# A change to a kernel

A Trainium2 kernel in raw Bass. Each change is traced through the code before it is run; then its result is given, and at the end why.

## The reference

~~~python
import numpy as np
import jax
import jax.numpy as jnp
def _softmax(x, axis=-1):
    return jax.nn.softmax(x, axis=axis)
def _gelu(x):
    return jax.nn.gelu(x, approximate=True)
def _silu(x):
    return jax.nn.silu(x)
def _sigmoid(x):
    return jax.nn.sigmoid(x)
def _layernorm(x, axis=-1, eps=1e-05):
    m = jnp.mean(x, axis=axis, keepdims=True)
    v = jnp.var(x, axis=axis, keepdims=True)
    return (x - m) / jnp.sqrt(v + eps)
def _scatter_add(tgt, idx, src, axis=0):
    return tgt.at[idx].add(src)
def _segment_sum(src, seg, n):
    return jax.ops.segment_sum(src, seg, n)
kernel_name = 'mk_adaln_d1_jaxref_r4_6c6e47'
def setup_inputs(seed: int=0):
    np.random.seed(seed)
    _w = jnp.asarray
    def _L0_attn_setup():
        import jax, jax.numpy as jnp
        import numpy as np
        D_MODEL = 256
        N_HEADS = 16
        HEAD_DIM = D_MODEL // N_HEADS
        NEG_INF = jnp.float32(-1e+30)
        def _alibi_causal_mask(S, dtype):
            q = jnp.arange(S)[:, None]
            k = jnp.arange(S)[None, :]
            return jnp.where(k <= q, -(q - k).astype(dtype), NEG_INF)
        key = jax.random.key(seed)
        ks = jax.random.split(key, 5)
        B, S, D = (4, 512, D_MODEL)
        scale = 1.0 / np.sqrt(D)
        x = jax.random.normal(ks[0], (B, S, D), dtype=jnp.float32)
        w_qkv = jax.random.normal(ks[1], (3 * D, D), dtype=jnp.float32) * scale
        b_qkv = jnp.zeros((3 * D,), dtype=jnp.float32)
        w_out = jax.random.normal(ks[2], (D, D), dtype=jnp.float32) * scale
        b_out = jnp.zeros((D,), dtype=jnp.float32)
        return {'x': x, 'w_qkv': w_qkv, 'b_qkv': b_qkv, 'w_out': w_out, 'b_out': b_out}
    _L0_attn_in = _L0_attn_setup()
    def _L0_ffn_setup():
        import jax, jax.numpy as jnp
        import numpy as np
        TOP_P = 0.3
        key = jax.random.key(seed)
        k1, k2, k3, k4 = jax.random.split(key, 4)
        B, S, D, H, E = (4, 1024, 256, 256, 8)
        x = jax.random.normal(k1, (B, S, D), dtype=jnp.float32)
        gate_W = jax.random.normal(k2, (E, D), dtype=jnp.float32) / np.float32(np.sqrt(D))
        expert_W = jax.random.normal(k3, (E, H, D), dtype=jnp.float32) / np.float32(np.sqrt(D))
        out_W = jax.random.normal(k4, (D, H), dtype=jnp.float32) / np.float32(np.sqrt(H))
        return {'x': x, 'gate_W': gate_W, 'expert_W': expert_W, 'out_W': out_W}
    _L0_ffn_in = _L0_ffn_setup()
    _L0_c = _w((lambda *s: np.random.randn(*s).astype(np.float32) * 0.05)(32, 256))
    _L0_wmod = _w((lambda *s: np.random.randn(*s).astype(np.float32) * 0.05)(256, 6 * 256) * 256 ** (-0.5))
    _d = {'L0_attn_x': _L0_attn_in['x'], 'L0_attn_w_qkv': _L0_attn_in['w_qkv'], 'L0_attn_b_qkv': _L0_attn_in['b_qkv'], 'L0_attn_w_out': _L0_attn_in['w_out'], 'L0_attn_b_out': _L0_attn_in['b_out'], 'L0_ffn_gate_W': _L0_ffn_in['gate_W'], 'L0_ffn_expert_W': _L0_ffn_in['expert_W'], 'L0_ffn_out_W': _L0_ffn_in['out_W'], 'L0_c': _L0_c, 'L0_wmod': _L0_wmod}
    _x0 = _d['L0_attn_x']
    _d['L0_attn_x'] = jax.random.normal(jax.random.fold_in(jax.random.key(seed), 1), (32, 512, 256), dtype=_x0.dtype)
    del _x0
    return _d
def reference(L0_attn_x, L0_attn_w_qkv, L0_attn_b_qkv, L0_attn_w_out, L0_attn_b_out, L0_ffn_gate_W, L0_ffn_expert_W, L0_ffn_out_W, L0_c, L0_wmod):
    def _L0_attn_ref(x, w_qkv, b_qkv, w_out, b_out):
        import jax, jax.numpy as jnp
        import numpy as np
        D_MODEL = 256
        N_HEADS = 16
        HEAD_DIM = D_MODEL // N_HEADS
        NEG_INF = jnp.float32(-1e+30)
        def _alibi_causal_mask(S, dtype):
            q = jnp.arange(S)[:, None]
            k = jnp.arange(S)[None, :]
            return jnp.where(k <= q, -(q - k).astype(dtype), NEG_INF)
        B, S, D = x.shape
        H, hd = (N_HEADS, HEAD_DIM)
        qkv = x @ w_qkv.T + b_qkv
        q, k, v = jnp.split(qkv, 3, axis=-1)
        q = q.reshape(B, S, H, hd).transpose(0, 2, 1, 3)
        k = k.reshape(B, S, H, hd).transpose(0, 2, 1, 3)
        v = v.reshape(B, S, H, hd).transpose(0, 2, 1, 3)
        scores = jnp.einsum('bhqd,bhkd->bhqk', q, k) / np.sqrt(hd)
        scores = scores + _alibi_causal_mask(S, scores.dtype)
        probs = jax.nn.softmax(scores, axis=-1)
        out = jnp.einsum('bhqk,bhkd->bhqd', probs, v)
        out = out.transpose(0, 2, 1, 3).reshape(B, S, D)
        return out @ w_out.T + b_out
    def _L0_ffn_ref(x, gate_W, expert_W, out_W):
        import jax, jax.numpy as jnp
        import numpy as np
        TOP_P = 0.3
        B, S, D = x.shape
        E = gate_W.shape[0]
        N = B * S
        p = jax.nn.softmax(jnp.einsum('bsd,ed->bse', x, gate_W), axis=-1).reshape(N, E)
        tpi = (p > TOP_P).astype(jnp.int32)
        cnt = jnp.sum(tpi[:, :, None] == jnp.arange(E)[None, None, :], axis=1)
        scale = cnt.astype(x.dtype) * p
        x2 = x.reshape(N, D)
        h = jnp.einsum('nd,ehd->neh', x2, expert_W)
        final = jnp.einsum('neh,ne->nh', h, scale)
        out = jnp.einsum('nh,dh->nd', final, out_W).reshape(B, S, D)
        return out
    x = L0_attn_x
    mod = (_silu(L0_c) @ L0_wmod).reshape(L0_c.shape[0], 6, 1, -1)
    sa, ca, ga, sb, cb, gb = (mod[:, 0], mod[:, 1], mod[:, 2], mod[:, 3], mod[:, 4], mod[:, 5])
    ga = (2 * (ga >= 0) - 1) * jnp.maximum(jnp.abs(ga), 0.25)
    gb = (2 * (gb >= 0) - 1) * jnp.maximum(jnp.abs(gb), 0.25)
    h = _layernorm(x, axis=-1) * (1 + ca) + sa
    x = x + ga * _L0_attn_ref(h, L0_attn_w_qkv, L0_attn_b_qkv, L0_attn_w_out, L0_attn_b_out)
    h = _layernorm(x, axis=-1) * (1 + cb) + sb
    x = x + gb * _L0_ffn_ref(h, L0_ffn_gate_W, L0_ffn_expert_W, L0_ffn_out_W)
    return x
_drawn_inputs = setup_inputs
def setup_inputs(seed=0):
    import zlib
    import numpy as np
    out = dict(_drawn_inputs(seed))
    spreads = {'L0_attn_b_qkv': (0.0, 0.294), 'L0_attn_b_out': (0.0, 0.32)}
    factors = {}
    for name, (base, spread) in spreads.items():
        noise = np.random.default_rng([zlib.crc32(name.encode()), seed]).standard_normal(out[name].shape)
        drawn = base * np.exp(spread * noise) if base else spread * noise
        out[name] = jnp.asarray(drawn.astype(out[name].dtype))
    for name, factor in factors.items():
        out[name] = (out[name] * factor).astype(out[name].dtype)
    return out
~~~

## The kernel

This version passes the check below. Parts that the changes do not touch are left out, as marked.

~~~python
from contextlib import ExitStack
import numpy as np
import concourse.bass as bass
from concourse import mybir
F32 = mybir.dt.float32
F16 = mybir.dt.float16
BF16 = mybir.dt.bfloat16
ALU = mybir.AluOpType
ACT = mybir.ActivationFunctionType
AX = mybir.AxisListType
P = 128
WS = 16.0
FS = 4 * WS * WS
QONE = 64.0
EPS = 1e-5
TOP_P = 0.3
SLOTS = 16
LOADS = 14
TURNED_AT, ROWS_AT, SET_DVE = 16, 24, 32
SET_PE = 2
STACK_DMAS = 10
def build(nc, x, w_qkv, b_qkv, w_out, b_out, gate_w, expert_w, out_w, cond, wmod,
          ident_d, mask_kq_d, mask_qk_d, kaug_d, out):
    NB, S, D = x.shape
    H, HD = 16, 16
    QT = S // P
    DC = D // P
    E = gate_w.shape[0]
    HP = H // 2
    assert (S, D, QT, DC) == (512, 256, 4, 2) and E == 8
    ctx = ExitStack()
    with ctx:
        def sb(name, shape, dt):
            return ctx.enter_context(nc.sbuf_tensor(name, shape, dt))
        def sem(name):
            return ctx.enter_context(nc.semaphore(name))
        def dram(name, shape, dt):
            return nc.dram_tensor(name, shape, dt, kind="Internal").ap()
        ps = ctx.enter_context(nc.psum_tensor("ps", [P, 8, 512], F32))
        ST, MX, PVB, MISC = 0, 3, 5, 6
        ident = sb("ident", [P, P], F32)
        identb = sb("identb", [P, P], BF16)
        mask_kq = sb("mask_kq", [P, P], BF16)
        mask_qk = sb("mask_qk", [P, P], BF16)
        wqkv_hi = sb("wqkv_hi", [P, DC, 3 * D], F16)
        wqkv_lo = sb("wqkv_lo", [P, DC, 3 * D], F16)
# ... lines 47 to 52 left out
        bqk = sb("bqk", [P, 4], F32)
        bv = sb("bv", [P, DC], F32)
        modT = sb("modT", [P, NB, 8], F32)
        zrow = sb("zrow", [2, 4 * S], F16)
        qs = sb("qs", [P, HP, S], F16)
        kz = sb("kz", [P, H, S], F16)
        prob = sb("prob", [P, 8, 10 * P], F32)
        va = sb("va", [P, QT, H, 32], F32)
# ... lines 61 to 63 left out
        xa = sb("xa", [P, QT, D], F32)
        xn_a = sb("xn_a", [P, QT, D], F32)
# ... lines 66 to 68 left out
        ve_a = sb("ve_a", [P, QT], F32)
        nm_a = sb("nm_a", [P, QT], F32)
        rs_a = sb("rs_a", [P, QT], F32)
# ... lines 72 to 88 left out
        x1 = sb("x1", [P, QT, D], F32)
        xn_c = sb("xn_c", [P, QT, D], F32)
# ... lines 91 to 93 left out
        ve_c = sb("ve_c", [P, QT], F32)
        nm_c = sb("nm_c", [P, QT], F32)
        rs_c = sb("rs_c", [P, QT], F32)
# ... lines 97 to 116 left out
        def lend(rows, *dims):
            size = int(np.prod(dims))
            got = spare[0:rows, taken[0]:taken[0] + size]
            taken[0] += size
            if len(dims) == 2:
                got = got.rearrange("p (a b) -> p a b", a=dims[0])
            if len(dims) == 3:
                got = got.rearrange("p (a b c) -> p a b c", a=dims[0], b=dims[1])
            return got
        wq_nat, wo_nat, ow_nat = lend(P, 6, D), lend(P, DC, D), lend(P, DC, D)
        ex_nat, g_nat, c_nat = lend(P, 2, DC, D), lend(E, D), lend(NB, D)
        wm_nat, b_raw, bo_bc = lend(P, DC, 6 * D), lend(P, 4), lend(NB, D)
        c_exp, c_silu, c_silu_t = lend(NB, D), lend(NB, D), lend(P, DC, NB)
        g_sgn, g_abs, mrow = lend(NB, 2 * D), lend(NB, 2 * D), lend(NB, 3 * D)
        ow_t = vst[:, 0:2, :]
        qk_d = dram("qk_d", [2, 2, 2, P, S], F16)
        negm_d = dram("negm_d", [4, 16, P], F16)
        ou_d = dram("ou_d", [4 * P, S], F32)
# ... lines 135 to 142 left out
        for name in ("ld_w", "set_dve", "set_pe", "set_act", "set_ready", "rows_stored", "kaug_loaded",
                     "xa_loaded", "moda_loaded", "lna_stats", "lna_aggr", "lna_ready", "rsa_ready", "xna_ready",
                     "ta_ready", "hfa_ready", "hha_ready", "hla_ready", "qk_ready", "qk_hi", "qk_lo",
                     "qk_stored0", "qk_stored1", "qk_stored2", "qk_stored3", "stack_loaded0", "stack_loaded1",
                     "v_ready", "v_evicted", "va_ready", "mx_ready", "mx_read", "mt_ready", "nm_ready",
                     "nm_stored", "aug_loaded", "st_ready", "exp_done", "pv_done", "ou_ready", "ou_stored",
                     "zc_loaded", "oc_loaded", "zr_ready", "rz_stored", "rz_loaded", "om_ready", "oh_ready",
                     "ol_ready", "out_ready", "ot_ready", "x1_ready", "xc_loaded", "ga_loaded", "xg_ready",
# ... lines 151 to 155 left out
        def wait(eng, name, value, passed=None):
            if isinstance(value, int) and value <= 0:
                return
            eng.wait_ge(s[name], value)
            if passed and not isinstance(value, int):
                eng.sem_inc(s[passed], 1)
        SIDE = {
            0: [("ta", 0, 1, 0), ("ta", 1, 1, 1)],
            2: [("qk", 0, 1, 0), ("mt", 1, 0, 1)],
            3: [("t2", 0, -2, 0), ("t2", 1, -2, 1)],
            4: [("qk", 1, 1, 0)],
            5: [("gate", 0, -2, 1)],
            6: [("moe", 0, -2, 0), ("mt", 2, 0, 1)],
            7: [("moe", 1, -2, 0)],
            8: [("qk", 2, 1, 1)],
            9: [("qk", 3, 1, 0)],
            10: [("moe", 2, -2, 1), ("mt", 3, 0, 0)],
            11: [("moe", 3, -2, 1)],
            12: [("v", 0, 1, 0)],
            13: [("v", 1, 1, 1)],
            14: [("out", 0, -1, 0), ("mt", 0, 1, 1)],
            15: [("out", 1, -1, 0)],
        }
        READ = {"ta": ("hha_ready", 2), "qk": ("qk_lo", 4), "mt": ("nm_ready", 4), "t2": ("hhc_ready", 2),
                "gate": ("gate_step", 8), "moe": ("zs_ready", 4), "v": ("v_evicted", 2), "out": ("ot_ready", 2)}
        def live(b):
            return not isinstance(b, int) or 0 <= b < NB
        def iterations(eng, one, first=-2):
            for i in range(first, 2):
                one(i)
            with eng.Fori(2, NB - 2) as i:
                one(i)
            for i in range(NB - 2, NB + 2):
                one(i)
        def side(i, t):
            for name, n, off, bank in SIDE.get(t, []):
                if live(i + off):
                    yield name, n, i + off, bank
# ... lines 194 to 202 left out
                    return None
            return None
        def max_at(i, t):
            return (i + 1, t - 10) if t >= 10 else (i, t + 6)
        PCOL = [0, 512, 1024, 896]
        CHUNK = [(0, 512, [0]), (512, 512, [1, 3]), (1024, 256, [2])]
        MPART = [[3], [2, 0], [1]]
        @block.sync
        def _(sp):
            n = [0]
            def ld(dst, src, **kw):
                sp.dma_start(dst, src, **kw).then_inc(s["ld_w"], 16)
                n[0] += 1
# ... lines 216 to 221 left out
            ld(g_nat, gate_w)
            ld(c_nat, cond)
            ld(wm_nat, wmod.rearrange("(k p) n -> p k n", p=P))
            ld(mask_kq[:], mask_kq_d)
            ld(mask_qk[:], mask_qk_d)
            ld(b_raw, b_qkv[0:2 * D].rearrange("(c p) -> p c", p=P), allow_slow_non_contiguous=True)
            ld(bv[:], b_qkv[2 * D:3 * D].rearrange("(c p) -> p c", p=P), allow_slow_non_contiguous=True)
            ld(bo_bc, b_out.rearrange("(o d) -> o d", o=1).broadcast_to([NB, D]))
            assert n[0] == LOADS, n[0]
            sp.wait_ge(s["set_ready"], 3)
            sp.dma_start(kz[0:3, :, :], kaug_d).then_inc(s["kaug_loaded"], 16)
            wait(sp, "set_dve", ROWS_AT, "passed_sp")
            sp.dma_start(rows_d, mrow).then_inc(s["rows_stored"], 16)
            sp.wait_ge(s["rows_stored"], 16)
            sp.wait_ge(s["kaug_loaded"], 16)
            wait(sp, "set_dve", SET_DVE, "passed_sp")
            wait(sp, "set_pe", SET_PE, "passed_sp")
            wait(sp, "set_ready", 3, "passed_sp")
            def load_a(b):
                wait(sp, "xna_ready", b * QT, "passed_sp")
                sp.dma_start(xa[:], x[b].rearrange("(t p) d -> p t d", p=P)).then_inc(s["xa_loaded"], 16)
                wait(sp, "hha_ready", b * 2, "passed_sp")
                sp.dma_start(mod_a[:], modT[:, b, 0:4]).then_inc(s["moda_loaded"], 16)
            def store_qk(b, n):
                wait(sp, "qk_lo", b * 4 + n + 1, "passed_sp")
                wait(sp, f"stack_loaded{n // 2}", b * STACK_DMAS * 16, "passed_sp")
                sp.dma_start(qk_d[n % 2, n // 2].rearrange("l p t -> p l t"), qk_st[:, n % 2]).then_inc(
                    s[f"qk_stored{n}"], 16)
            def load_stack(b, c):
                wait(sp, f"qk_stored{2 * c}", (b + 1) * 16, "passed_sp")
                wait(sp, f"qk_stored{2 * c + 1}", (b + 1) * 16, "passed_sp")
                wait(sp, "st_ready", b * 48 - 48 + 24 * (c + 1), "passed_sp")
                done = s[f"stack_loaded{c}"]
                pr = slice(4 * c, 4 * c + 4)
                sp.dma_start(qs[1:3, pr, :], zrow[:].rearrange("p (a t) -> p a t", a=4)).then_inc(done, 16)
                for r, part in enumerate((0, 0, 1)):
                    sp.dma_start(qs[32 * (r + 1):32 * (r + 2), pr, :],
                                 qk_d[0, c, part].rearrange("(a r) t -> r a t", a=4)).then_inc(done, 16)
                for r, part in enumerate((0, 1, 0)):
                    for j in range(2):
                        lo = 32 * (r + 1) + 16 * j
                        sp.dma_start(kz[lo:lo + 16, 8 * c + j:8 * c + 8:2, :],
                                     qk_d[1, c, part].rearrange("(a j r) t -> j r a t", a=4, j=2)[j]
                                     ).then_inc(done, 16)
            def store_negm(b, g):
                wait(sp, "nm_ready", b * 4 + g + 1, "passed_sp")
                wait(sp, "aug_loaded", (b * 4 + g) * 16, "passed_sp")
                sp.dma_start(negm_d[g], negm[:]).then_inc(s["nm_stored"], 16)
            def load_aug(b, g):
                wait(sp, "nm_stored", (b * 4 + g + 1) * 16, "passed_sp")
                sp.dma_start(qs[1:3, 2 * g:2 * g + 2, :],
# ... lines 273 to 307 left out
            def load_modc(b):
                wait(sp, "hhc_ready", b * 2, "passed_sp")
                sp.dma_start(mod_c[:], modT[:, b, 4:8]).then_inc(s["modc_loaded"], 16)
            def store_res(b):
                wait(sp, "res_ready", (b + 1) * 2, "passed_sp")
                sp.dma_start(out[b].rearrange("(t p) d -> p t d", p=P), res[:]).then_inc(s["res_stored"], 16)
            SP = {
                0: [(load_stack, 1, 0)],
                1: [(load_gb, None, -2)],
                2: [(load_c, None, -1), (store_negm, 1, 0)],
                3: [(load_aug, 1, 0), (load_a, None, 2)],
                4: [(store_qk, 0, 1), (store_ou, 3, -1)],
                5: [(load_ga, None, -1), (load_o, None, -1), (store_qk, 1, 1)],
                6: [(store_negm, 2, 0)],
                7: [(load_aug, 2, 0), (store_rz, None, -1)],
                8: [(load_stack, 0, 1), (load_rz, None, -1), (store_ou, 0, 0)],
                10: [(store_qk, 2, 1), (store_negm, 3, 0)],
                11: [(load_aug, 3, 0), (store_qk, 3, 1)],
                12: [(store_ou, 1, 0), (load_modc, None, -1)],
                13: [(store_res, None, -2)],
                14: [(store_negm, 0, 1)],
                15: [(load_aug, 0, 1)],
            }
            SP[0].append((store_ou, 2, -1))
            def one(i):
                for t in range(SLOTS):
                    for f, n, off in SP.get(t, []):
                        if live(i + off):
                            f(*([i + off] if n is None else [i + off, n]))
# ... lines 337 to 339 left out
        def _(pe):
# ... lines 341 to 368 left out
            for n, part in enumerate((2, 5)):
                for k in range(DC):
                    x_ = mm(ps[0:NB, 1, n * D:(n + 1) * D], c_silu_t[:, k, :],
                            wm_nat[:, k, part * D:(part + 1) * D], start=(k == 0), stop=(k == DC - 1))
            x_.then_inc(s["set_pe"], 1)
            pe.wait_ge(s["set_dve"], SET_DVE)
            pe.wait_ge(s["set_ready"], 3)
            pe.wait_ge(s["kaug_loaded"], 16)
            def products(dst, pairs, last_sem=None):
                for n, (a, b) in enumerate(pairs):
                    x_ = mm(dst, a, b, start=(n == 0), stop=(n == len(pairs) - 1))
# ... lines 380 to 444 left out
            def scores(b, h, n):
                if h % 4 == 0 and n == 0:
                    wait(pe, "aug_loaded", (b * 4 + h // 4 + 1) * 16)
                wait(pe, "exp_done", b * 48 + 3 * h + n - 2)
                col = 0
                for kt in CHUNK[n][2]:
                    w = (QT - kt) * P
                    mm(ps[:, ST + n, col:col + w], kz[:, h, kt * P:(kt + 1) * P], qs[:, h // 2, kt * P:],
                       start=True, stop=False)
                    x_ = mm(ps[:, ST + n, col:col + P], identb[:], mask_kq[:], start=False, stop=True)
                    col += w
                x_.then_inc(s["st_ready"], 1)
            def row_scores(b, h, n):
                if h % 8 == 0 and n == 0:
                    wait(pe, f"stack_loaded{h // 8}", (b + 1) * STACK_DMAS * 16)
                wait(pe, "mx_read", b * 48 + 3 * h + n - 1)
                bank = MX + (3 * h + n) % 2
                col = 0
                for qt in MPART[n]:
# ... lines 464 to 467 left out
                    col += w
                x_.then_inc(s["mx_ready"], 1)
            def weigh(b, g, kt):
                if kt == 0:
                    wait(pe, "exp_done", b * 48 + 12 * (g + 1))
                    wait(pe, "va_ready", b * 4 + g + 1)
                    wait(pe, "ou_ready", b * 4 + g)
                for j in range(4):
                    h = 4 * g + j
                    w = (QT - kt) * P
                    x_ = mm(ps[32 * j:32 * j + 32, PVB, kt * P:S], va[:, kt, h, :],
                            prob[:, h % 8, PCOL[kt]:PCOL[kt] + w], start=(kt == 0), stop=(kt == QT - 1))
                x_.then_inc(s["pv_done"], 1)
            def one(i):
                for t in range(SLOTS):
# ... lines 483 to 503 left out
        def _(act):
            act.wait_ge(s["ld_w"], LOADS * 16)
            nc.scalar.activation(c_exp, c_nat, ACT.Exp, scale=-1.0).then_inc(s["set_act"], 1)
            wait(act, "set_dve", SET_DVE)
            wait(act, "set_ready", 3)
            wait(act, "rows_stored", 16)
            def exp(b, h, n):
                if n == 0 and h % 4 == 0:
                    wait(act, "pv_done", b * 16 + h - 4)
                wait(act, "st_ready", b * 48 + 3 * h + n + 1)
                at, w, _ = CHUNK[n]
                nc.scalar.activation(prob[:, h % 8, at:at + w], ps[:, ST + n, 0:w], ACT.Exp,
                                     scale=1.0 / FS).then_inc(s["exp_done"], 1)
            def turned(b, n, bank, ready, mod, loaded, hf, hh, hf_sem, hh_sem, hl_sem, users):
                wait(act, ready, b * 2 + n + 1)
                wait(act, loaded, (b + 1) * 16)
                wait(act, hl_sem, b * 2)
                for name, per in users:
# ... lines 522 to 576 left out
            def one(i):
                for t in range(SLOTS):
# ... lines 579 to 585 left out
                        exp(i, t, 2)
                    for name, n, b, bank in side(i, t):
                        side_step(name, n, b, bank)
                    if t == 5 and live(i - 2):
                        gate_exp(i - 2)
                    if t == 11 and live(i - 1):
                        o_hi(i - 1)
            iterations(act, one)
        @block.vector
        def _(dve):
            v = nc.vector
            k = [0]
            def step(ins):
                k[0] += 1
                ins.then_inc(s["set_dve"], 1)
                dve.wait_ge(s["set_dve"], k[0])
# ... lines 602 to 608 left out
            def split(hi, lo, src):
                step(v.tensor_scalar(hi, src, WS, None, ALU.mult))
                step(v.scalar_tensor_tensor(lo, src, WS, hi, ALU.mult, ALU.subtract))
# ... lines 612 to 618 left out
                split(gw_hi[:, c, :], gw_lo[:, c, :], flat[:, (20 + c) * P:(20 + c) * P + E])
                step(v.tensor_copy(c_silu_t[:, c, :], flat[:, (22 + c) * P:(22 + c) * P + NB]))
            step(v.tensor_scalar(bqk[:], b_raw, WS, None, ALU.mult))
            assert k[0] == TURNED_AT, k[0]
            dve.wait_ge(s["set_pe"], 2)
            g = ps[0:NB, 1, :]
            step(v.tensor_scalar(g_sgn, g, 0.0, 2.0, ALU.is_ge, ALU.mult))
# ... lines 626 to 636 left out
            for c in range(DC):
                split(moe_hi[:, c, :], moe_lo[:, c, :], ps[:, 6 + c, :])
            assert k[0] == SET_DVE, k[0]
            dve.wait_ge(s["set_ready"], 3)
            dve.wait_ge(s["rows_stored"], 16)
            def stats(b, xt, st, mv, ve, nm, loaded, names, norm, rs):
                wait(dve, *loaded)
                wait(dve, norm, b * QT)
                s_st, s_ag, s_rdy = names
                for t in range(QT):
                    v.bn_stats(st[:, t, :], xt[:, t, :]).then_inc(s[s_st], 1)
                wait(dve, s_st, (b + 1) * QT, "passed_dve")
                for t in range(QT):
                    v.bn_aggr(mv[:, t, :], st[:, t, :]).then_inc(s[s_ag], 1)
                wait(dve, s_ag, (b + 1) * QT)
                wait(dve, rs, b)
                v.tensor_scalar(ve[:], mv[:, :, 1], EPS, None, ALU.add).then_inc(s[s_rdy], 1)
                v.tensor_scalar(nm[:], mv[:, :, 0], -1.0, None, ALU.mult).then_inc(s[s_rdy], 1)
# ... lines 655 to 684 left out
            def gates(b, src):
                N = 8
# ... lines 687 to 713 left out
            def maxima(b, h, n):
                g, j = h // 4, h % 4
                if n == 0 and j == 0:
                    wait(dve, "mt_ready", b * 4 + g - 3)
                wait(dve, "mx_ready", b * 48 + 3 * h + n + 1)
                bank = MX + (3 * h + n) % 2
                col = 0
                for qt in MPART[n]:
                    w = (qt + 1) * P
                    x_ = v.tensor_reduce(mxt[:, g, 4 * j + qt:4 * j + qt + 1], ps[:, bank, col:col + w], AX.X, ALU.max)
                    col += w
                x_.then_inc(s["mx_read"], 1)
            def invert(b):
                wait(dve, "zc_loaded", (b + 1) * 16)
                wait(dve, "rz_stored", b * 16)
                v.reciprocal(zr[:], zc[:]).then_inc(s["zr_ready"], 1)
            def normalise(b):
                wait(dve, "oc_loaded", (b + 1) * 32)
                wait(dve, "rz_loaded", (b + 1) * 32)
                wait(dve, "ol_ready", b * 2)
                v.tensor_tensor(om[:], oc[:], rz[:], ALU.mult).then_inc(s["om_ready"], 1)
# ... lines 735 to 740 left out
            def one(i):
                for t in range(SLOTS):
# ... lines 743 to 745 left out
                        maxima(bm, hm, 1)
                    for name, n, b, bank in side(i, t):
                        side_step(name, n, b, bank)
                    if t == 0 and live(i - 2):
                        stats(i - 2, x1, st_c, mv_c, ve_c, nm_c, ("x1_ready", (i - 2 + 1) * 2),
                              ("lnc_stats", "lnc_aggr", "lnc_ready"), "xnc_ready", "rsc_ready")
                    if t == 12 and live(i + 2):
                        stats(i + 2, xa, st_a, mv_a, ve_a, nm_a, ("xa_loaded", (i + 2 + 1) * 16),
                              ("lna_stats", "lna_aggr", "lna_ready"), "xna_ready", "rsa_ready")
                    if t == 7 and live(i - 1):
                        invert(i - 1)
                    if t == 11 and live(i - 1):
                        normalise(i - 1)
                        o_lo(i - 1)
                    if live(bm):
                        maxima(bm, hm, 2)
            iterations(dve, one)
        @block.gpsimd
        def _(pool):
# ... lines 765 to 768 left out
            q.memset(neg_half[:], -0.5)
            q.memset(zrow[:], 0.0).then_inc(s["set_ready"], 1)
            pool.wait_ge(s["set_ready"], 2)
            q.memset(qs[0:1, :, :], QONE).then_inc(s["set_ready"], 1)
            pool.wait_ge(s["set_ready"], 3)
            pool.wait_ge(s["rows_stored"], 16)
            wait(pool, "set_dve", SET_DVE, "passed_pool")
            wait(pool, "set_pe", SET_PE, "passed_pool")
            def norm(b, xt, xn, ve, nm, rs, ready, rs_sem, xn_sem, turned_sem):
                wait(pool, ready, (b + 1) * 2, "passed_pool")
                q.tensor_tensor(rs[:], ve[:], neg_half[:], ALU.pow).then_inc(s[rs_sem], 1)
                wait(pool, rs_sem, b + 1, "passed_pool")
                wait(pool, turned_sem, b * 2, "passed_pool")
                for t in range(QT):
                    q.tensor_scalar(xn[:, t, :], xt[:, t, :], nm[:, t:t + 1], rs[:, t:t + 1], ALU.add,
                                    ALU.mult).then_inc(s[xn_sem], 1)
            def spread(b, g):
                wait(pool, "v_evicted", (b + 1) * 2, "passed_pool")
                wait(pool, "pv_done", b * 16 - 4 * (3 - g), "passed_pool")
                q.tensor_scalar(va[:, :, 4 * g:4 * g + 4, 0:HD],
                                vst[:, :, 64 * g:64 * g + 64].rearrange("p t (h d) -> p t h d", h=4),
                                1.0, 0.0, ALU.mult, ALU.add).then_inc(s["va_ready"], 1)
            def add_bias(b):
                wait(pool, "xc_loaded", (b + 1) * 16, "passed_pool")
                wait(pool, "ga_loaded", (b + 1) * 16, "passed_pool")
                wait(pool, "x1_ready", b * 2, "passed_pool")
                q.tensor_tensor(xg[:], xc[:], ga_bc[:, 1:2, :].broadcast_to([P, QT, D]), ALU.add).then_inc(s["xg_ready"], 1)
            def residual(b, n):
                wait(pool, "ot_ready", b * 2 + n + 1, "passed_pool")
                wait(pool, "xg_ready", b + 1, "passed_pool")
                wait(pool, "lnc_stats", b * QT, "passed_pool")
                wait(pool, "xnc_ready", b * QT, "passed_pool")
                wait(pool, "res_ready", b * 2, "passed_pool")
                q.tensor_tensor(x1[:, 2 * n:2 * n + 2, :], ot[:, 2 * n:2 * n + 2, :], xg[:, 2 * n:2 * n + 2, :],
                                ALU.add).then_inc(s["x1_ready"], 1)
            def finish(b, n):
                wait(pool, "zs_ready", b * 4 + 2 * n + 2, "passed_pool")
                wait(pool, "gb_loaded", (b + 1) * 16, "passed_pool")
                wait(pool, "res_ready", b * 2, "passed_pool")
                t = slice(2 * n, 2 * n + 2)
                q.tensor_tensor(zg[:, t, :], zs[:, t, :], gb_bc[:].rearrange("p (o d) -> p o d", o=1).broadcast_to([P, 2, D]),
                                ALU.mult).then_inc(s["zg_ready"], 1)
                wait(pool, "zg_ready", b * 2 + n + 1, "passed_pool")
                wait(pool, "res_stored", b * 16, "passed_pool")
                q.tensor_tensor(res[:, t, :], zg[:, t, :], x1[:, t, :], ALU.add).then_inc(s["res_ready"], 1)
            def one(i):
                if live(i - 2):
                    norm(i - 2, x1, xn_c, ve_c, nm_c, rs_c, "lnc_ready", "rsc_ready", "xnc_ready", "t2_ready")
                if live(i):
                    for g in range(3):
                        spread(i, g)
                    spread(i, 3)
                if live(i - 2):
                    finish(i - 2, 0)
                if live(i - 1):
                    add_bias(i - 1)
                if live(i - 2):
                    finish(i - 2, 1)
                if live(i + 2):
                    norm(i + 2, xa, xn_a, ve_a, nm_a, rs_a, "lna_ready", "rsa_ready", "xna_ready", "ta_ready")
                if live(i - 1):
                    residual(i - 1, 0)
                    residual(i - 1, 1)
            iterations(pool, one)
_INS = ["L0_attn_x", "L0_attn_w_qkv", "L0_attn_b_qkv", "L0_attn_w_out", "L0_attn_b_out", "L0_ffn_gate_W",
        "L0_ffn_expert_W", "L0_ffn_out_W", "L0_c", "L0_wmod"]
def constants():
    import ml_dtypes
    at = np.arange(P)
    later = at[:, None] > at[None, :]
    kq = np.where(later, -1e30, 0.0).astype(ml_dtypes.bfloat16)
    aug = np.zeros((3, 16, 512), np.float16)
    aug[0] = np.arange(512) * (FS / QONE)
    aug[1, 0::2] = FS
    aug[2, 1::2] = FS
    return {"ident": np.eye(P, dtype=np.float32), "mask_kq": kq, "mask_qk": np.ascontiguousarray(kq.T), "kaug": aug}
def kernel(**inputs):
    import concourse.bacc as bacc
    from concourse.bass_utils import run_bass_kernel_spmd
# ... lines 848 to 850 left out
    args = [nc.dram_tensor(f"in_{name}", a.shape, mybir.dt.from_np(a.dtype), kind="ExternalInput").ap()
            for name, a in arrays.items()]
    shape = arrays["L0_attn_x"].shape
    out = nc.dram_tensor("out_0", shape, F32, kind="ExternalOutput").ap()
# ... lines 855 to 858 left out
~~~

## The check

Each version is built for the chip and then run in the instruction-level simulator with its race detector on. The run must end, and the outputs must be finite and agree with the reference within bounds. A version can fail by a data race, a semaphore race, a deadlock, NaN or inf, wrong values, a read of memory that it has not written, or a refusal by the build. The simulator fills memory that was never written with NaN and refuses most reads of bytes that still belong to an earlier tile. The race detector takes semaphore waits and drains, with what follows from them, as order. Queue order serves between TensorE's matmuls and transposes, except in the row-tile case below; on another engine it does not order a compute instruction's write after an earlier compute instruction's read, whatever the distance. It also counts as data races, when nothing orders them, two engines on one PSUM bank and 32-partition quadrant, reads included; two matmuls from different row tiles of one tiling mode into one bank and quadrant; and two Pool instructions in which different Q7 cores both read or both write the same 16 partitions, the cores being counted from each operand's start partition. A wait on an engine's compute instruction covers its earlier compute instructions. Most reads of SBUF or PSUM bytes last written under another tensor's name are refused, padding included.

## Change 1, to the kernel above

~~~diff
--- before.py
+++ after.py
@@ -15,12 +15,13 @@
 EPS = 1e-5
 TOP_P = 0.3
 SLOTS = 16
-LOADS = 14
-TURNED_AT, ROWS_AT, SET_DVE = 16, 24, 32
+LOADS = 13
+TURNED_AT, ROWS_AT, SET_DVE = 17, 25, 33
 SET_PE = 2
+AUG = 18
 STACK_DMAS = 10
 def build(nc, x, w_qkv, b_qkv, w_out, b_out, gate_w, expert_w, out_w, cond, wmod,
-          ident_d, mask_kq_d, mask_qk_d, kaug_d, out):
+          ident_d, mask_qk_d, kaug_d, qaug_d, out):
     NB, S, D = x.shape
     H, HD = 16, 16
     QT = S // P
@@ -40,7 +41,6 @@
         ST, MX, PVB, MISC = 0, 3, 5, 6
         ident = sb("ident", [P, P], F32)
         identb = sb("identb", [P, P], BF16)
-        mask_kq = sb("mask_kq", [P, P], BF16)
         mask_qk = sb("mask_qk", [P, P], BF16)
         wqkv_hi = sb("wqkv_hi", [P, DC, 3 * D], F16)
         wqkv_lo = sb("wqkv_lo", [P, DC, 3 * D], F16)
@@ -53,7 +53,7 @@
         bqk = sb("bqk", [P, 4], F32)
         bv = sb("bv", [P, DC], F32)
         modT = sb("modT", [P, NB, 8], F32)
-        zrow = sb("zrow", [2, 4 * S], F16)
+        zrow = sb("zrow", [2, 2 * S], F16)
         qs = sb("qs", [P, HP, S], F16)
         kz = sb("kz", [P, H, S], F16)
         prob = sb("prob", [P, 8, 10 * P], F32)
@@ -128,6 +128,7 @@
         wm_nat, b_raw, bo_bc = lend(P, DC, 6 * D), lend(P, 4), lend(NB, D)
         c_exp, c_silu, c_silu_t = lend(NB, D), lend(NB, D), lend(P, DC, NB)
         g_sgn, g_abs, mrow = lend(NB, 2 * D), lend(NB, 2 * D), lend(NB, 3 * D)
+        m_nat = lend(P, P)
         ow_t = vst[:, 0:2, :]
         qk_d = dram("qk_d", [2, 2, 2, P, S], F16)
         negm_d = dram("negm_d", [4, 16, P], F16)
@@ -144,6 +145,7 @@
                      "xa_loaded", "moda_loaded", "lna_stats", "lna_aggr", "lna_ready", "rsa_ready", "xna_ready",
                      "ta_ready", "hfa_ready", "hha_ready", "hla_ready", "qk_ready", "qk_hi", "qk_lo",
                      "qk_stored0", "qk_stored1", "qk_stored2", "qk_stored3", "stack_loaded0", "stack_loaded1",
+                     "stack_loaded2", "stack_loaded3", "masked",
                      "v_ready", "v_evicted", "va_ready", "mx_ready", "mx_read", "mt_ready", "nm_ready",
                      "nm_stored", "aug_loaded", "st_ready", "exp_done", "pv_done", "ou_ready", "ou_stored",
                      "zc_loaded", "oc_loaded", "zr_ready", "rz_stored", "rz_loaded", "om_ready", "oh_ready",
@@ -160,20 +162,20 @@
             if passed and not isinstance(value, int):
                 eng.sem_inc(s[passed], 1)
         SIDE = {
-            0: [("ta", 0, 1, 0), ("ta", 1, 1, 1)],
-            2: [("qk", 0, 1, 0), ("mt", 1, 0, 1)],
-            3: [("t2", 0, -2, 0), ("t2", 1, -2, 1)],
-            4: [("qk", 1, 1, 0)],
-            5: [("gate", 0, -2, 1)],
-            6: [("moe", 0, -2, 0), ("mt", 2, 0, 1)],
-            7: [("moe", 1, -2, 0)],
-            8: [("qk", 2, 1, 1)],
-            9: [("qk", 3, 1, 0)],
-            10: [("moe", 2, -2, 1), ("mt", 3, 0, 0)],
-            11: [("moe", 3, -2, 1)],
-            12: [("v", 0, 1, 0)],
-            13: [("v", 1, 1, 1)],
-            14: [("out", 0, -1, 0), ("mt", 0, 1, 1)],
+            0: [("ta", 0, 1, 0), ("ta", 1, 1, 1), ("mt", 1, 0, 0)],
+            2: [("qk", 0, 1, 1)],
+            3: [("qk", 1, 1, 0)],
+            4: [("t2", 0, -2, 1), ("t2", 1, -2, 0), ("mt", 2, 0, 1)],
+            5: [("v", 0, 1, 0)],
+            6: [("gate", 0, -2, 1)],
+            7: [("moe", 0, -2, 0)],
+            8: [("qk", 2, 1, 1), ("mt", 3, 0, 0)],
+            9: [("qk", 3, 1, 1)],
+            10: [("moe", 1, -2, 0)],
+            11: [("moe", 2, -2, 1)],
+            12: [("moe", 3, -2, 0), ("mt", 0, 1, 1)],
+            13: [("v", 1, 1, 0)],
+            14: [("out", 0, -1, 1)],
             15: [("out", 1, -1, 0)],
         }
         READ = {"ta": ("hha_ready", 2), "qk": ("qk_lo", 4), "mt": ("nm_ready", 4), "t2": ("hhc_ready", 2),
@@ -203,9 +205,9 @@
                     return None
             return None
         def max_at(i, t):
-            return (i + 1, t - 10) if t >= 10 else (i, t + 6)
-        PCOL = [0, 512, 1024, 896]
-        CHUNK = [(0, 512, [0]), (512, 512, [1, 3]), (1024, 256, [2])]
+            return (i + 1, t - 8) if t >= 8 else (i, t + 8)
+        CHUNK = [[(0, 0, 1), (1, 1, 1), (2, 2, 1), (3, 3, 1)], [(0, 1, 3), (2, 3, 1)], [(1, 2, 2)]]
+        PCOL = {0: 4 * P, 1: 8 * P, 2: 7 * P}
         MPART = [[3], [2, 0], [1]]
         @block.sync
         def _(sp):
@@ -222,21 +224,21 @@
             ld(g_nat, gate_w)
             ld(c_nat, cond)
             ld(wm_nat, wmod.rearrange("(k p) n -> p k n", p=P))
-            ld(mask_kq[:], mask_kq_d)
-            ld(mask_qk[:], mask_qk_d)
+            ld(m_nat, mask_qk_d)
             ld(b_raw, b_qkv[0:2 * D].rearrange("(c p) -> p c", p=P), allow_slow_non_contiguous=True)
             ld(bv[:], b_qkv[2 * D:3 * D].rearrange("(c p) -> p c", p=P), allow_slow_non_contiguous=True)
             ld(bo_bc, b_out.rearrange("(o d) -> o d", o=1).broadcast_to([NB, D]))
             assert n[0] == LOADS, n[0]
-            sp.wait_ge(s["set_ready"], 3)
-            sp.dma_start(kz[0:3, :, :], kaug_d).then_inc(s["kaug_loaded"], 16)
+            sp.wait_ge(s["set_ready"], 2)
+            sp.dma_start(kz[0:AUG, :, :], kaug_d).then_inc(s["kaug_loaded"], 16)
+            sp.dma_start(qs[0:AUG, :, :], qaug_d).then_inc(s["kaug_loaded"], 16)
             wait(sp, "set_dve", ROWS_AT, "passed_sp")
             sp.dma_start(rows_d, mrow).then_inc(s["rows_stored"], 16)
             sp.wait_ge(s["rows_stored"], 16)
-            sp.wait_ge(s["kaug_loaded"], 16)
+            sp.wait_ge(s["kaug_loaded"], 32)
             wait(sp, "set_dve", SET_DVE, "passed_sp")
             wait(sp, "set_pe", SET_PE, "passed_sp")
-            wait(sp, "set_ready", 3, "passed_sp")
+            wait(sp, "set_ready", 2, "passed_sp")
             def load_a(b):
                 wait(sp, "xna_ready", b * QT, "passed_sp")
                 sp.dma_start(xa[:], x[b].rearrange("(t p) d -> p t d", p=P)).then_inc(s["xa_loaded"], 16)
@@ -244,24 +246,26 @@
                 sp.dma_start(mod_a[:], modT[:, b, 0:4]).then_inc(s["moda_loaded"], 16)
             def store_qk(b, n):
                 wait(sp, "qk_lo", b * 4 + n + 1, "passed_sp")
-                wait(sp, f"stack_loaded{n // 2}", b * STACK_DMAS * 16, "passed_sp")
+                for g in (n // 2 * 2, n // 2 * 2 + 1):
+                    wait(sp, f"stack_loaded{g}", b * STACK_DMAS * 16, "passed_sp")
                 sp.dma_start(qk_d[n % 2, n // 2].rearrange("l p t -> p l t"), qk_st[:, n % 2]).then_inc(
                     s[f"qk_stored{n}"], 16)
-            def load_stack(b, c):
+            def load_stack(b, g):
+                c, at = g // 2, 64 * (g % 2)
                 wait(sp, f"qk_stored{2 * c}", (b + 1) * 16, "passed_sp")
                 wait(sp, f"qk_stored{2 * c + 1}", (b + 1) * 16, "passed_sp")
-                wait(sp, "st_ready", b * 48 - 48 + 24 * (c + 1), "passed_sp")
-                done = s[f"stack_loaded{c}"]
-                pr = slice(4 * c, 4 * c + 4)
-                sp.dma_start(qs[1:3, pr, :], zrow[:].rearrange("p (a t) -> p a t", a=4)).then_inc(done, 16)
+                wait(sp, "st_ready", b * 48 - 48 + 12 * (g + 1), "passed_sp")
+                done = s[f"stack_loaded{g}"]
+                pr = slice(2 * g, 2 * g + 2)
+                sp.dma_start(qs[1:3, pr, :], zrow[:].rearrange("p (a t) -> p a t", a=2)).then_inc(done, 16)
                 for r, part in enumerate((0, 0, 1)):
                     sp.dma_start(qs[32 * (r + 1):32 * (r + 2), pr, :],
-                                 qk_d[0, c, part].rearrange("(a r) t -> r a t", a=4)).then_inc(done, 16)
+                                 qk_d[0, c, part, at:at + 64, :].rearrange("(a r) t -> r a t", a=2)).then_inc(done, 16)
                 for r, part in enumerate((0, 1, 0)):
                     for j in range(2):
                         lo = 32 * (r + 1) + 16 * j
-                        sp.dma_start(kz[lo:lo + 16, 8 * c + j:8 * c + 8:2, :],
-                                     qk_d[1, c, part].rearrange("(a j r) t -> j r a t", a=4, j=2)[j]
+                        sp.dma_start(kz[lo:lo + 16, 4 * g + j:4 * g + 4:2, :],
+                                     qk_d[1, c, part, at:at + 64, :].rearrange("(a j r) t -> j r a t", a=2, j=2)[j]
                                      ).then_inc(done, 16)
             def store_negm(b, g):
                 wait(sp, "nm_ready", b * 4 + g + 1, "passed_sp")
@@ -312,23 +316,21 @@
                 wait(sp, "res_ready", (b + 1) * 2, "passed_sp")
                 sp.dma_start(out[b].rearrange("(t p) d -> p t d", p=P), res[:]).then_inc(s["res_stored"], 16)
             SP = {
-                0: [(load_stack, 1, 0)],
-                1: [(load_gb, None, -2)],
-                2: [(load_c, None, -1), (store_negm, 1, 0)],
-                3: [(load_aug, 1, 0), (load_a, None, 2)],
-                4: [(store_qk, 0, 1), (store_ou, 3, -1)],
-                5: [(load_ga, None, -1), (load_o, None, -1), (store_qk, 1, 1)],
-                6: [(store_negm, 2, 0)],
-                7: [(load_aug, 2, 0), (store_rz, None, -1)],
-                8: [(load_stack, 0, 1), (load_rz, None, -1), (store_ou, 0, 0)],
-                10: [(store_qk, 2, 1), (store_negm, 3, 0)],
-                11: [(load_aug, 3, 0), (store_qk, 3, 1)],
-                12: [(store_ou, 1, 0), (load_modc, None, -1)],
-                13: [(store_res, None, -2)],
-                14: [(store_negm, 0, 1)],
-                15: [(load_aug, 0, 1)],
+                0: [(load_stack, 3, 0), (store_ou, 2, -1)],
+                1: [(load_gb, None, -2), (store_negm, 1, 0)],
+                2: [(load_aug, 1, 0), (load_c, None, -1)],
+                3: [(store_qk, 0, 1), (load_a, None, 2)],
+                4: [(store_qk, 1, 1), (store_ou, 3, -1)],
+                5: [(load_stack, 0, 1), (store_negm, 2, 0), (load_o, None, -1)],
+                6: [(load_aug, 2, 0), (load_ga, None, -1)],
+                7: [(store_rz, None, -1)],
+                8: [(load_stack, 1, 1), (load_rz, None, -1), (store_ou, 0, 0)],
+                9: [(store_negm, 3, 0), (store_qk, 2, 1)],
+                10: [(load_aug, 3, 0), (store_qk, 3, 1)],
+                12: [(load_stack, 2, 1), (store_ou, 1, 0), (load_modc, None, -1)],
+                13: [(store_negm, 0, 1), (store_res, None, -2)],
+                14: [(load_aug, 0, 1)],
             }
-            SP[0].append((store_ou, 2, -1))
             def one(i):
                 for t in range(SLOTS):
                     for f, n, off in SP.get(t, []):
@@ -372,8 +374,8 @@
                             wm_nat[:, k, part * D:(part + 1) * D], start=(k == 0), stop=(k == DC - 1))
             x_.then_inc(s["set_pe"], 1)
             pe.wait_ge(s["set_dve"], SET_DVE)
-            pe.wait_ge(s["set_ready"], 3)
-            pe.wait_ge(s["kaug_loaded"], 16)
+            pe.wait_ge(s["set_ready"], 2)
+            pe.wait_ge(s["kaug_loaded"], 32)
             def products(dst, pairs, last_sem=None):
                 for n, (a, b) in enumerate(pairs):
                     x_ = mm(dst, a, b, start=(n == 0), stop=(n == len(pairs) - 1))
@@ -447,16 +449,14 @@
                     wait(pe, "aug_loaded", (b * 4 + h // 4 + 1) * 16)
                 wait(pe, "exp_done", b * 48 + 3 * h + n - 2)
                 col = 0
-                for kt in CHUNK[n][2]:
-                    w = (QT - kt) * P
-                    mm(ps[:, ST + n, col:col + w], kz[:, h, kt * P:(kt + 1) * P], qs[:, h // 2, kt * P:],
-                       start=True, stop=False)
-                    x_ = mm(ps[:, ST + n, col:col + P], identb[:], mask_kq[:], start=False, stop=True)
-                    col += w
+                for kt, qt, w in CHUNK[n]:
+                    x_ = mm(ps[:, ST + n, col:col + w * P], kz[:, h, kt * P:(kt + 1) * P],
+                            qs[:, h // 2, qt * P:(qt + w) * P], start=True, stop=True)
+                    col += w * P
                 x_.then_inc(s["st_ready"], 1)
             def row_scores(b, h, n):
-                if h % 8 == 0 and n == 0:
-                    wait(pe, f"stack_loaded{h // 8}", (b + 1) * STACK_DMAS * 16)
+                if h % 4 == 0 and n == 0:
+                    wait(pe, f"stack_loaded{h // 4}", (b + 1) * STACK_DMAS * 16)
                 wait(pe, "mx_read", b * 48 + 3 * h + n - 1)
                 bank = MX + (3 * h + n) % 2
                 col = 0
@@ -470,13 +470,19 @@
             def weigh(b, g, kt):
                 if kt == 0:
                     wait(pe, "exp_done", b * 48 + 12 * (g + 1))
+                    wait(pe, "masked", b * 16 + 4 * (g + 1))
                     wait(pe, "va_ready", b * 4 + g + 1)
                     wait(pe, "ou_ready", b * 4 + g)
                 for j in range(4):
                     h = 4 * g + j
-                    w = (QT - kt) * P
-                    x_ = mm(ps[32 * j:32 * j + 32, PVB, kt * P:S], va[:, kt, h, :],
-                            prob[:, h % 8, PCOL[kt]:PCOL[kt] + w], start=(kt == 0), stop=(kt == QT - 1))
+                    x_ = mm(ps[32 * j:32 * j + 32, PVB, kt * P:(kt + 1) * P], va[:, kt, h, :],
+                            prob[:, h % 8, kt * P:(kt + 1) * P], start=(kt == 0), stop=(kt == QT - 1))
+                if kt < QT - 1:
+                    for j in range(4):
+                        h = 4 * g + j
+                        w = (QT - 1 - kt) * P
+                        x_ = mm(ps[32 * j:32 * j + 32, PVB, (kt + 1) * P:S], va[:, kt, h, :],
+                                prob[:, h % 8, PCOL[kt]:PCOL[kt] + w], start=False, stop=False)
                 x_.then_inc(s["pv_done"], 1)
             def one(i):
                 for t in range(SLOTS):
@@ -505,13 +511,13 @@
             act.wait_ge(s["ld_w"], LOADS * 16)
             nc.scalar.activation(c_exp, c_nat, ACT.Exp, scale=-1.0).then_inc(s["set_act"], 1)
             wait(act, "set_dve", SET_DVE)
-            wait(act, "set_ready", 3)
+            wait(act, "set_ready", 2)
             wait(act, "rows_stored", 16)
             def exp(b, h, n):
                 if n == 0 and h % 4 == 0:
                     wait(act, "pv_done", b * 16 + h - 4)
                 wait(act, "st_ready", b * 48 + 3 * h + n + 1)
-                at, w, _ = CHUNK[n]
+                at, w = [(0, 512), (512, 512), (1024, 256)][n]
                 nc.scalar.activation(prob[:, h % 8, at:at + w], ps[:, ST + n, 0:w], ACT.Exp,
                                      scale=1.0 / FS).then_inc(s["exp_done"], 1)
             def turned(b, n, bank, ready, mod, loaded, hf, hh, hf_sem, hh_sem, hl_sem, users):
@@ -586,9 +592,9 @@
                         exp(i, t, 2)
                     for name, n, b, bank in side(i, t):
                         side_step(name, n, b, bank)
-                    if t == 5 and live(i - 2):
+                    if t == 6 and live(i - 2):
                         gate_exp(i - 2)
-                    if t == 11 and live(i - 1):
+                    if t == 10 and live(i - 1):
                         o_hi(i - 1)
             iterations(act, one)
         @block.vector
@@ -619,6 +625,7 @@
                 split(gw_hi[:, c, :], gw_lo[:, c, :], flat[:, (20 + c) * P:(20 + c) * P + E])
                 step(v.tensor_copy(c_silu_t[:, c, :], flat[:, (22 + c) * P:(22 + c) * P + NB]))
             step(v.tensor_scalar(bqk[:], b_raw, WS, None, ALU.mult))
+            step(v.tensor_copy(mask_qk[:], m_nat))
             assert k[0] == TURNED_AT, k[0]
             dve.wait_ge(s["set_pe"], 2)
             g = ps[0:NB, 1, :]
@@ -637,7 +644,7 @@
             for c in range(DC):
                 split(moe_hi[:, c, :], moe_lo[:, c, :], ps[:, 6 + c, :])
             assert k[0] == SET_DVE, k[0]
-            dve.wait_ge(s["set_ready"], 3)
+            dve.wait_ge(s["set_ready"], 2)
             dve.wait_ge(s["rows_stored"], 16)
             def stats(b, xt, st, mv, ve, nm, loaded, names, norm, rs):
                 wait(dve, *loaded)
@@ -746,7 +753,7 @@
                         maxima(bm, hm, 1)
                     for name, n, b, bank in side(i, t):
                         side_step(name, n, b, bank)
-                    if t == 0 and live(i - 2):
+                    if t == 1 and live(i - 2):
                         stats(i - 2, x1, st_c, mv_c, ve_c, nm_c, ("x1_ready", (i - 2 + 1) * 2),
                               ("lnc_stats", "lnc_aggr", "lnc_ready"), "xnc_ready", "rsc_ready")
                     if t == 12 and live(i + 2):
@@ -754,8 +761,9 @@
                               ("lna_stats", "lna_aggr", "lna_ready"), "xna_ready", "rsa_ready")
                     if t == 7 and live(i - 1):
                         invert(i - 1)
+                    if t == 10 and live(i - 1):
+                        normalise(i - 1)
                     if t == 11 and live(i - 1):
-                        normalise(i - 1)
                         o_lo(i - 1)
                     if live(bm):
                         maxima(bm, hm, 2)
@@ -769,8 +777,6 @@
             q.memset(neg_half[:], -0.5)
             q.memset(zrow[:], 0.0).then_inc(s["set_ready"], 1)
             pool.wait_ge(s["set_ready"], 2)
-            q.memset(qs[0:1, :, :], QONE).then_inc(s["set_ready"], 1)
-            pool.wait_ge(s["set_ready"], 3)
             pool.wait_ge(s["rows_stored"], 16)
             wait(pool, "set_dve", SET_DVE, "passed_pool")
             wait(pool, "set_pe", SET_PE, "passed_pool")
@@ -811,37 +817,49 @@
                 wait(pool, "zg_ready", b * 2 + n + 1, "passed_pool")
                 wait(pool, "res_stored", b * 16, "passed_pool")
                 q.tensor_tensor(res[:, t, :], zg[:, t, :], x1[:, t, :], ALU.add).then_inc(s["res_ready"], 1)
+            def mask(b, h):
+                wait(pool, "exp_done", b * 48 + 3 * h + 1, "passed_pool")
+                d = prob[:, h % 8, 0:4 * P].rearrange("p (a t) -> p a t", a=4)
+                q.affine_select(out=d, in_=d, compare_op=ALU.is_ge, fill=0.0, base=0, pattern=[[0, 4], [1, P]],
+                                channel_multiplier=-1).then_inc(s["masked"], 1)
             def one(i):
-                if live(i - 2):
-                    norm(i - 2, x1, xn_c, ve_c, nm_c, rs_c, "lnc_ready", "rsc_ready", "xnc_ready", "t2_ready")
-                if live(i):
-                    for g in range(3):
-                        spread(i, g)
-                    spread(i, 3)
-                if live(i - 2):
-                    finish(i - 2, 0)
-                if live(i - 1):
-                    add_bias(i - 1)
-                if live(i - 2):
-                    finish(i - 2, 1)
-                if live(i + 2):
-                    norm(i + 2, xa, xn_a, ve_a, nm_a, rs_a, "lna_ready", "rsa_ready", "xna_ready", "ta_ready")
-                if live(i - 1):
-                    residual(i - 1, 0)
-                    residual(i - 1, 1)
+                for t in range(SLOTS):
+                    if live(i):
+                        mask(i, t)
+                    if t == 1 and live(i - 2):
+                        norm(i - 2, x1, xn_c, ve_c, nm_c, rs_c, "lnc_ready", "rsc_ready", "xnc_ready", "t2_ready")
+                    if t == 0 and live(i):
+                        for g in range(3):
+                            spread(i, g)
+                    if t == 4 and live(i):
+                        spread(i, 3)
+                    if t == 5 and live(i - 1):
+                        add_bias(i - 1)
+                    if t == 11 and live(i - 2):
+                        finish(i - 2, 0)
+                    if t == 12 and live(i + 2):
+                        norm(i + 2, xa, xn_a, ve_a, nm_a, rs_a, "lna_ready", "rsa_ready", "xna_ready", "ta_ready")
+                    if t == 13 and live(i - 2):
+                        finish(i - 2, 1)
+                    if t == 15 and live(i - 1):
+                        residual(i - 1, 0)
+                        residual(i - 1, 1)
             iterations(pool, one)
 _INS = ["L0_attn_x", "L0_attn_w_qkv", "L0_attn_b_qkv", "L0_attn_w_out", "L0_attn_b_out", "L0_ffn_gate_W",
         "L0_ffn_expert_W", "L0_ffn_out_W", "L0_c", "L0_wmod"]
 def constants():
-    import ml_dtypes
     at = np.arange(P)
-    later = at[:, None] > at[None, :]
-    kq = np.where(later, -1e30, 0.0).astype(ml_dtypes.bfloat16)
-    aug = np.zeros((3, 16, 512), np.float16)
-    aug[0] = np.arange(512) * (FS / QONE)
-    aug[1, 0::2] = FS
-    aug[2, 1::2] = FS
-    return {"ident": np.eye(P, dtype=np.float32), "mask_kq": kq, "mask_qk": np.ascontiguousarray(kq.T), "kaug": aug}
+    qk = np.where(at[None, :] > at[:, None], -1e30, 0.0).astype(np.float32)
+    kaug = np.zeros((AUG, 16, 512), np.float16)
+    kaug[0] = np.arange(512) * (FS / QONE)
+    kaug[1, 0::2] = FS
+    kaug[2, 1::2] = FS
+    qaug = np.zeros((AUG, 8, 512), np.float16)
+    qaug[0] = QONE
+    for r in range(1, AUG - 2):
+        kaug[2 + r, :, 32 * r:32 * r + 32] = FS
+        qaug[2 + r, :, 0:32 * r] = -60000.0
+    return {"ident": np.eye(P, dtype=np.float32), "mask_qk": qk, "kaug": kaug, "qaug": qaug}
 def kernel(**inputs):
     import concourse.bacc as bacc
     from concourse.bass_utils import run_bass_kernel_spmd
~~~

### Trace

**Step 1. The hunks in order.**
- Constants: `LOADS` 13, `TURNED_AT, ROWS_AT, SET_DVE = 17, 25, 33`, `AUG = 18`; parameter `qaug_d` replaces `mask_kq_d`.
- `mask_kq` removed, `zrow` halved, `m_nat` lent, four `stack_loaded` semaphores, `masked` added.
- `SIDE` reordered over banks 0 and 1; `max_at` now 8 ahead; `CHUNK`, `PCOL` remapped.
- SP: DMAs into rows 0:18 of `kz` and `qs`; stacks per group; schedule.
- PE: `scores` without mask matmul, `row_scores` waits, `weigh` split in two loops.
- ACT, DVE: `exp` columns, shifted slots, copy into `mask_qk`.
- Pool: row-0 memset of `qs` removed, `mask` added, slot order.
- `constants`: `kaug`, `qaug`.

**Step 2. Setup counts.** `mask_kq` loses its load and `m_nat` replaces the direct `mask_qk` load: 14 - 1 = 13. One DVE `step` before `TURNED_AT` moves 16, 24, 32 to 17, 25, 33. `set_ready` loses its third increment, and every printed wait for 3 outside Pool becomes 2; Pool's goes with the memset. Pool previously waited for 2 before writing `qs[0:1]`. The initial clears are in left-out lines, but a wait on the `zrow` increment covers earlier Pool work. `kaug_loaded` gets two DMAs, and both SP and PE wait for the full 32, so no partial count is used.

**Step 3. Does `m_nat` fit?** The lent sizes are 1536+512+512+1024+256+256+3072+4+256+256+256+64+512+512+768 = 9796 floats, and 128 more give 9924. The size of `spare` is left out; `prob` has 10240 per partition, though the alias is not printed. DVE reads `m_nat` after its load, since the steps around it depend on loaded data, and ACT's first `exp` follows `wait(act, "set_dve", SET_DVE)`.

**Step 4. Augmented rows.** `r` runs 1 to 15, so rows 3 to 17, inside 18. A key in 32-block r has 1024, and queries below 32r have -60000, both exact in fp16. The product divided by `FS` is -60000, whose exp is 0. Valid pairs have q >= 32r and receive 0. Row 0 of `qs` is 64 from the DMA. Rows 1:3 start at zero and remain owned by the stack and aug loads.

**Step 5. Can the unmasked triangle overflow?** Within one 32-block a future key gains at most 31 from alibi, plus a score difference of several units. exp of roughly 45 is about 3e19, finite in fp32. The select then replaces it, rather than multiplying it.

**Step 6. Columns.** Chunk 0 gives the diagonals kt at 128kt. Chunk 1 places key 0 against queries 1..3 at 512..895, and key 2 against query 3 at 896..1023. Chunk 2 places key 1 against 2..3 at 1024..1279. `PCOL` = 512, 1024, 896 matches. In `mask`, the value is t - p with `is_ge`; the partition is the key and t the query, so q >= k is kept. `prob` is SBUF, legal for Pool, and in place each core keeps its own partitions.

**Step 7. Accumulation bits in `weigh`.** At kt=0, `start=True` on columns 0:128 clears the bank's bits in quadrant j. The second loop writes 128:512 with `start=False`: clear bits mean overwrite, as the Trainium skill's PSUM page states. Could another head's start clear them later? Head j+1 starts in another quadrant, and all four starts precede the second loop. At kt=1, 128:256 and 256:512 both accumulate. Width sums are 512, 384, 256, 128, as before.

**Step 8. `prob` ordering.** `mask(b,h)` waits `exp_done` 48b+3h+1, chunk 0. Later chunks write columns 512 upward. PE waits `masked` 16b+4(g+1). `exp(b,8,0)` waits `pv_done` 16b+4, which PE reaches only past that mask wait. For h=0 the value 16b-4 means group 2 of b-1, heads 8..11, the same slots. Ordered on both sides.

**Step 9. Stacks.** Each group issues 1+3+6 = 10 DMAs, 160 per batch. Group g uses rows 64(g%2) to +64: two pairs of 32. `st_ready` 48b-48+12(g+1) is the previous batch's last score of that group: for b=1, 12, 24, 36, 48. Each next batch's increments come after PE consumed the full count. `store_qk` waits for both groups that read its `qk_d` half.

**Step 10. Maxima timing.** Slots 0..7 handle heads 8..15, slots 8..15 heads 0..7 of i+1. Groups end at slots 3, 7, 11, 15, and `mt` runs at 4, 8, 12 and the next 0. Stacks are issued on SP at 5, 8, 12, 0 for first use at 8, 12, 0, 4. `store_negm`/`load_aug` pairs follow at 5/6, 9/10, 13/14, 1/2. Consistent.

**Step 11. Is there a cycle through Pool?** Pool slot 5 `add_bias` waits on `load_ga`, at SP slot 6. SP first passes `load_stack(0,1)` (scores of head 3), `store_negm(2,0)` (mt at 4), and `load_aug`. None needs a mask beyond head 5. `finish(i-2,0)` at 11 needs moe 0 and 1, slots 7 and 10; `finish(...,1)` at 13 needs moe 3 at 12. `norm(i-2)` at 1 meets DVE stats at 1. `norm(i+2)` at 12 meets stats at 12. `residual` at 15 needs out 1 at 15, while its mask has gone first. SP slot 13 `store_res` needs Pool slot 13 only. For i=-2 and -1 masks are not live; at NB and NB+1 the tail has none. No cycle appears on printed lines.

**Step 12. Pool buffers.** `residual` writes `x1` after `res_ready` 2b, so after both earlier finishes. `xg` is rewritten after `x1_ready` 2b. `zg` is guarded by `res_ready` 2b. The `v` step for i+1 moved to slot 5 and overwrites `vst` read by `spread(i,3)` at Pool slot 4. Its wait is left out; waiting there could not deadlock, since `pv_done` 16i comes from the previous group 3.

**Step 13. Misc banks.** Slot 0 now uses bank 0 twice (`ta` 0, `mt` 1) and slot 4 uses bank 1 twice (`t2` 0, `mt` 2). The helper finding the bank's previous user is left out, so whether it looks within a slot cannot be settled.

**Step 14. Weighing.** No printed line yields a failure. The riskiest new access is Pool's in-place select on `prob`, closed by `wait(pe, "masked", b * 16 + 4 * (g + 1))` and the `pv_done` wait in `exp`. The main residual doubt is a data race through the unseen bank helper or the unseen `vst` wait. The forecast is a pass.

Verdict before the run: it passes the check (chance of passing: 77 in 100).

### Result

The version passed the check.

## Why change 1 passed

A near version produced NaN or inf:

~~~text
NonfiniteError: dt.float32@ps_set:[[4096, 128], [1, 512]]_acted has 2961 nonfinite elements, 4.51812744140625%
~~~

From that version to this one (the hunks that bear on the fault; 4 others are left out):

~~~diff
--- before.py
+++ after.py
@@ -19,7 +19,8 @@
 TURNED_AT, ROWS_AT, SET_DVE = 17, 25, 33
 SET_PE = 2
+AUG = 18
 STACK_DMAS = 10
 def build(nc, x, w_qkv, b_qkv, w_out, b_out, gate_w, expert_w, out_w, cond, wmod,
-          ident_d, mask_qk_d, kaug_d, out):
+          ident_d, mask_qk_d, kaug_d, qaug_d, out):
     NB, S, D = x.shape
     H, HD = 16, 16
@@ -229,13 +230,14 @@
             ld(bo_bc, b_out.rearrange("(o d) -> o d", o=1).broadcast_to([NB, D]))
             assert n[0] == LOADS, n[0]
-            sp.wait_ge(s["set_ready"], 3)
-            sp.dma_start(kz[0:3, :, :], kaug_d).then_inc(s["kaug_loaded"], 16)
+            sp.wait_ge(s["set_ready"], 2)
+            sp.dma_start(kz[0:AUG, :, :], kaug_d).then_inc(s["kaug_loaded"], 16)
+            sp.dma_start(qs[0:AUG, :, :], qaug_d).then_inc(s["kaug_loaded"], 16)
             wait(sp, "set_dve", ROWS_AT, "passed_sp")
             sp.dma_start(rows_d, mrow).then_inc(s["rows_stored"], 16)
             sp.wait_ge(s["rows_stored"], 16)
-            sp.wait_ge(s["kaug_loaded"], 16)
+            sp.wait_ge(s["kaug_loaded"], 32)
             wait(sp, "set_dve", SET_DVE, "passed_sp")
             wait(sp, "set_pe", SET_PE, "passed_sp")
-            wait(sp, "set_ready", 3, "passed_sp")
+            wait(sp, "set_ready", 2, "passed_sp")
             def load_a(b):
                 wait(sp, "xna_ready", b * QT, "passed_sp")
@@ -851,9 +851,14 @@
     at = np.arange(P)
     qk = np.where(at[None, :] > at[:, None], -1e30, 0.0).astype(np.float32)
-    aug = np.zeros((3, 16, 512), np.float16)
-    aug[0] = np.arange(512) * (FS / QONE)
-    aug[1, 0::2] = FS
-    aug[2, 1::2] = FS
-    return {"ident": np.eye(P, dtype=np.float32), "mask_qk": qk, "kaug": aug}
+    kaug = np.zeros((AUG, 16, 512), np.float16)
+    kaug[0] = np.arange(512) * (FS / QONE)
+    kaug[1, 0::2] = FS
+    kaug[2, 1::2] = FS
+    qaug = np.zeros((AUG, 8, 512), np.float16)
+    qaug[0] = QONE
+    for r in range(1, AUG - 2):
+        kaug[2 + r, :, 32 * r:32 * r + 32] = FS
+        qaug[2 + r, :, 0:32 * r] = -60000.0
+    return {"ident": np.eye(P, dtype=np.float32), "mask_qk": qk, "kaug": kaug, "qaug": qaug}
 def kernel(**inputs):
     import concourse.bacc as bacc
~~~

The open question was the unmasked half of the diagonal blocks. `scores` no longer adds -1e30, so ScalarE takes exp before `affine_select` zeroes keys later than the query. Row 0 of `kz` times `QONE` adds the key position, so a key d places later gains d in the exponent, up to 127 in a 128-wide block. fp32 exp overflows a little above 88.

The near version had only three augmented rows. A gap of 89 to 127 occurs 39 * 40 / 2 = 780 times per block, 3120 in four blocks. The message counts 2961 of 128 * 512 = 65536 elements in an activated `ps` operand, 512 wide like chunk 0; score differences likely account for the rest.

This version has `qaug[2 + r, :, 0:32 * r] = -60000.0` against `kaug[2 + r, :, 32 * r:32 * r + 32] = FS`. After the 1/FS scale, every key in a later 32-block gets -60000 and exp gives 0. Inside one 32-block the gain is at most 31. The DMA into `qs[0:AUG, :, :]` and the wait for `kaug_loaded` 32 put the rows in place first.

The deciding rule is in the message: the simulator rejects a nonfinite activation output, even though the select would overwrite it. The earlier kernel was protected by `identb` times `mask_kq`, accumulated before exp. The near version's result on a chip: not run.

The trace in hindsight. The forecast was right. Steps 4 and 5 decided it: -60000 for later 32-blocks, and a gain of at most 31 inside one. Step 5's "several units" of score difference was an estimate, since no printed bound gives it; the run stayed finite. Step 14 named the select as the riskiest access, while the near failure lay in the exp before it. Steps 2, 3, 12 and 13 met left-out lines: the initial clears, the size of `spare`, the wait before `vst` is overwritten, and the helper behind two uses of one bank in slots 0 and 4. The pass settles these for the simulator only.

To carry over. When a causal mask moves from before exp to after it, bound the exponent of every masked element, positional bias included, because the discarded values must be finite too.
